# A change to a kernel

A Trainium2 kernel in raw Bass. Each change is traced through the code before it is run; then its result is given, and at the end why.

## The inputs

From the reference program:

~~~python
kernel_name = 'mk_xattn_ffn_d2_seqx_r8_4cc5ed'
~~~

The reference program's inputs, by name, type and shape:

~~~text
x: float32 [32, 128, 128]
ctx_1024: float32 [32, 128, 128]
mask_BxSxS2_ik1: int32 [32, 128, 128]
L0_xattn_Wq: float32 [128, 128]
L0_xattn_Wk: float32 [128, 128]
L0_xattn_Wv: float32 [128, 128]
L0_xattn_Wo: float32 [128, 128]
L0_ffn_W1: float32 [512, 128]
L0_ffn_b1: float32 [512]
L0_ffn_W2: float32 [128, 512]
L0_ffn_b2: float32 [128]
L1_xattn_Wq: float32 [128, 128]
L1_xattn_bq: float32 [128]
L1_xattn_Wk: float32 [32, 128]
L1_xattn_bk: float32 [32]
L1_xattn_Wv: float32 [32, 128]
L1_xattn_bv: float32 [32]
L1_xattn_Wo: float32 [128, 128]
L1_xattn_bo: float32 [128]
L1_xattn_ln_g: float32 [128]
L1_xattn_ln_b: float32 [128]
L1_ffn_wg_red: float32 [16, 128]
L1_ffn_wg: float32 [8, 16]
L1_ffn_w1: float32 [8, 128, 512]
L1_ffn_b1: float32 [8, 512]
L1_ffn_w2: float32 [8, 512, 128]
L1_ffn_b2: float32 [8, 128]
~~~

## The kernel

This version passes the check below. Parts that the changes do not touch are left out, as marked.

~~~python
from contextlib import ExitStack
import numpy as np
import concourse.bass as bass
from concourse import mybir
ALU = mybir.AluOpType
ACT = mybir.ActivationFunctionType
AX = mybir.AxisListType
F32 = mybir.dt.float32
BF16 = mybir.dt.bfloat16
F16 = mybir.dt.float16
I32 = mybir.dt.int32
B, S, D = 32, 128, 128
HEADS, DK = 16, 8
KV1 = 4
FF = 512
FC = FF // 128
EXPERTS, GATE = 8, 16
QUARTERS = 4
HQ = HEADS // QUARTERS
PAIR = 2 * S
PAIRS = B // 2
BODY = 6
AHEAD = 8
START = -4
EARLY = 6
NB = (B - AHEAD) // BODY
# ... lines 27 to 34 stand in the diff
SCALE = float(1.0 / np.sqrt(np.float32(DK)))
MASKED = -float(2.0 ** 100)
LN_EPS = 1e-5
RW = 2 * D + 4
SCORE_AT, TOKEN_AT = 2 * D, 2 * D + 1
TOKENS = B * S
# ... lines 41 to 43 left out
TURNS = 3
BIG_ROUND = 12582912.0
def build(nc, a, out):
    ctx = ExitStack()
    with ctx:
        def sb(name, shape, dt=F32):
            return ctx.enter_context(nc.sbuf_tensor(name, shape, dt))
        sems = {}
        def sem(name):
            if name not in sems:
                sems[name] = ctx.enter_context(nc.semaphore(name))
# ... lines 55 to 63 stand in the diff
        HEADED = bank[5][:, 0:HEADS * HALF]
        QK = bank[6]
        OUTT, OUTP = bank[7][:, 0:128], bank[7][:, 128:256]
        XR = sb("XR", [128, B, RW])
        X = XR[:, :, D:2 * D]
        eye = sb("eye", [128, 128])
        eyeb = sb("eyeb", [128, 128], BF16)
        ones = sb("ones", [128, 128])
        warm = sb("warm", [128, 1])
        negI = sb("negI", [128, 128], BF16)
        upper = sb("upper", [128, 128], BF16)
        cosT = sb("cosT", [128, 128])
        sinT = sb("sinT", [128, 128])
# ... lines 77 to 95 left out
        mask = sb("mask", [128, BODY, 128], BF16)
# ... lines 97 to 101 left out
        xnT = sb("xnT", [128, PAIR])
        shift = sb("shift", [128, 2])
        rotA = [sb(f"rotA{i}", [128, PAIR]) for i in range(2)]
        rotB = [sb(f"rotB{i}", [128, PAIR]) for i in range(2)]
# ... lines 106 to 118 stand in the diff
        onorm = sb("onorm", [128, 128])
        ostat = sb("ostat", [128, 6])
# ... lines 121 to 128 left out
        fxnT = sb("fxnT", [128, 2, PAIR])
        hT = sb("hT", [128, 2, FC, PAIR])
        qred = sb("qred", [128, 2])
        qgam = sb("qgam", [128, 2])
        def carve(tile, *widths):
            flat = tile[:].rearrange("p h s -> p (h s)").bitcast(F32)
# ... lines 135 to 149 stand in the diff
        wgn = sb("wgn", [EXPERTS, 3])
        wgs = sb("wgs", [EXPERTS, 2, GATE])
# ... lines 152 to 155 left out
        spent = P32[:].rearrange("p c n -> p (c n)")
# ... lines 157 to 162 left out
        order = sb("order", [128, B])
        sloti = sb("sloti", [128, B], I32)
# ... lines 165 to 170 stand in the diff
        base = sb("base", [1, BLOCKS], I32)
        ends = sb("ends", [1, EXPERTS], I32)
        expert = sb("expert", [1, BLOCKS], I32)
        before = sb("before", [128, 128], BF16)
        onesb = sb("onesb", [128, 128], BF16)
        rows_d = nc.dram_tensor("expert_rows", [(EXPERTS + 1) * REGION, RW], F32, kind="Internal").ap()
        xd = a["x"].rearrange("b s d -> s b d")
        maskd = a["mask"].rearrange("b q k -> q b k")
        ctxd = a["ctxT"]
# ... lines 180 to 186 stand in the diff
            (W1Q[:], a["W1Q"]), (W1K[:], a["W1K"]), (W1V[:], a["W1V"]), (W1O[:], a["W1O"]),
            (cols[:, 0:4], a["cols"]),
# ... lines 189 to 197 left out
            (M1[:], a["M1"].rearrange("e p n -> p e n")),
            (M2[:], a["M2"].rearrange("e (c p) n -> p e c n", p=128)),
# ... lines 200 to 205 stand in the diff
            step(t, t % BODY)
        def run_early(step, p):
            if isinstance(p, int) and p >= PAIRS - EARLY:
                run(step, p - (PAIRS - EARLY) - AHEAD)
        def body_loop(eng, step, first=-AHEAD):
            for t in range(first, BODY):
# ... lines 212 to 226 left out
        def is_batch(t):
            return not isinstance(t, int) or 0 <= t < B
# ... lines 229 to 232 left out
        def turn(k):
            return k // 2 % 3
        def turns(k):
            return body["i"] + k // BODY + 1
# ... lines 237 to 249 left out
        def _(sp):
# ... lines 251 to 256 left out
            def attention(L):
                T0, P0 = L * B, L * PAIRS
                n_kv = (HEADS, KV1)[L]
                def known(value):
                    return value if isinstance(value, int) else sp.snap(value)
                def load_ctx(k):
                    p, b = pair(k), turn(k)
                    if is_pair(p):
                        read, column = known(p + P0 - 2), known(p * PAIR)
                        sp.wait_ge(sem("v_projected"), count(read))
                        sp.dma_start(ctxT[b][:], ctxd[:, bass.ds(column, PAIR)]).then_inc(sem(f"ctx_loaded{L}{b}"), 16)
                def load_adj(k):
                    p, b = pair(k), turn(k)
                    if is_pair(p):
                        made, row = known(p - 2), known(p * 2)
                        sp.wait_ge(sem("mask_made"), count(made))
                        sp.dma_start(adj[b][:], maskd[:, bass.ds(row, 2), :]).then_inc(sem(f"adj_loaded{b}"), 16)
# ... lines 274 to 297 stand in the diff
                        stack_q(j + 4)
                    else:
# ... lines 300 to 306 left out
            for t in range(-AHEAD, START):
                run(step, t)
                if t == -AHEAD + 1:
                    for dst, src in other_loads:
                        sp.dma_start(dst, src).then_inc(sem("weights_loaded"), 16)
# ... lines 312 to 317 stand in the diff
            sp.wait_ge(sem("zeros_set"), 1)
            sp.dma_start(rows_d[0:DUMMIES * 128, 0:2 * D].rearrange("(n p) w -> p n w", p=128),
                         zero.unsqueeze(1).broadcast_to([128, DUMMIES, 2 * D])).then_inc(sem("rows_blank"), 16)
            sp.dma_start(rows_d[0:DUMMIES * 128, 2 * D:RW], a["tails"][0:DUMMIES * 128]).then_inc(sem("rows_blank"), 16)
            sp.dma_start(blank[:, :, 2 * D:RW], a["tails"][DUMMIES * 128:].rearrange("(e p) w -> p e w", p=128)
                         ).then_inc(sem("tails_loaded"), 16)
            body_loop(sp, attention(1))
            sp.wait_ge(sem("tails_loaded"), 16)
            sp.wait_ge(sem("ends_ready"), 1)
            for e in range(EXPERTS):
                row = sp.value_load(ends[0:1, e:e + 1], min_val=0, max_val=(EXPERTS + 1) * REGION - 128)
                sp.dma_start(rows_d[bass.ds(row, 128), :], blank[:, e, :]).then_inc(sem("rows_blank"), 16)
# ... lines 330 to 342 left out
            rows = {}
# ... lines 344 to 354 left out
        def _(pe):
# ... lines 356 to 364 left out
            def attention(L):
                T0, P0 = L * B, L * PAIRS
                n_kv = (HEADS, KV1)[L]
                m = n_kv * DK
                NORM = (2, 4)[L]
                WQ, WK, WV, WO = ((W0[:, 0, :], W0[:, 2, :], W0[:, 4, :], W0[:, 5, :]) if L == 0 else
                                  (W1Q[:], W1K[:], W1V[:], W1O[:]))
                def xn_transposes(k, t):
                    p = pair(k)
                    if is_pair(p):
# ... lines 375 to 377 left out
                        for b in range(2):
                            mm = nc.tensor.transpose(XNT[:, b * S:(b + 1) * S], xn[:, b, :], eye[:])
                        mm.then_inc(sem("xn_transposed"), 1)
                def project_q(k, half):
                    p = pair(k)
                    if is_pair(p) and half <= 1 - L:
# ... lines 384 to 389 left out
                        mm = nc.tensor.matmul(QK[:, half * PAIR:(half + 1) * PAIR], W0[:, 1, :] if half else WQ, xnT[:],
# ... lines 391 to 393 left out
                def project_k(k, half):
                    p, b = pair(k), turn(k)
                    if is_pair(p) and half <= 1 - L:
# ... lines 397 to 402 left out
                        mm = nc.tensor.matmul(QK[0:m, half * PAIR:(half + 1) * PAIR], W0[:, 3, :] if half else WK, ctxT[b][:],
                                              start=True, stop=True)
                        if half == 1 - L:
                            mm.then_inc(sem("k_projected"), 1)
                def project_v(k, t):
                    p, b = pair(k), turn(k)
                    if is_pair(p):
# ... lines 410 to 412 left out
                        headed_seen(t - 1)
                        for h in range(2):
# ... lines 415 to 480 stand in the diff
                        pe.wait_ge(sem("outs_ready"), t + T0 + 1)
                        headed_seen(t - 1)
                        if k % 2 == 0:
                            pe.wait_ge(sem("v_ready"), pairs_before(pair(k + 4)) + P0 + 1)
                        else:
                            pe.wait_ge(sem("xnT_ready"), pairs_before(pair(k + 7)) + P0 + 1)
                        for n in range(2):
                            mm = nc.tensor.transpose(HEADED[:, n * 128:(n + 1) * 128], outs[:, n, :], eye[:])
                        mm.then_inc(sem("headed"), 1)
                def max_transpose(t):
                    pe.wait_ge(sem("attn_added"), count((t + T0) - 3))
# ... lines 492 to 498 stand in the diff
                        if L == 0:
                            pe.wait_ge(sem("out_norm0"), 2 * t + 2)
                        else:
                            pe.wait_ge(sem("out_centred"), t + 1)
                        pe.wait_ge(sem("outT_ready"), count(t + T0))
                        nc.tensor.transpose(OUTT, (onorm if L == 0 else oln)[:], eye[:]).then_inc(sem("out_transposed"), 1)
                def out_project(t):
                    if is_batch(t):
                        if is_batch(t + 3):
                            pe.wait_ge(sem("negmaxT_ready"), t + T0 + 4)
                        pe.wait_ge(sem("outT_ready"), t + T0 + 1)
                        mm = nc.tensor.matmul(OUTP, oT[:], WO, start=True, stop=True)
                        mm.then_inc(sem("out_projected"), 1)
                def project(j, half):
                    if j % 2 == 0:
                        project_q(j + 6, half)
                    else:
# ... lines 516 to 535 stand in the diff
                        xn_transposes(j + 7, t)
                    out_project(t - 2)
                return step
            def ffn(early):
                def transposes(p, b):
                    if is_pair(p):
                        pe.wait_ge(sem("f_xn_ready"), 2 * p + 2)
                        pe.wait_ge(sem("f_xnT_ready"), count(p - 1))
                        for h in range(2):
                            mm = nc.tensor.transpose(bank[b][:, h * S:(h + 1) * S], fxn[:, b, h, :], eye[:])
                        mm.then_inc(sem("f_transposed"), 1)
                def up(p, b):
                    if is_pair(p):
                        pe.wait_ge(sem("f_xnT_ready"), p + 1)
                        for c in range(FC):
                            if c % 2 == 0:
                                pe.wait_ge(sem("f_relu"), count(FC * (p - 1) + c + 2))
                            mm = nc.tensor.matmul(bank[2 + c // 2][:, c % 2 * PAIR:(c % 2 + 1) * PAIR], F1[:, c * 128:(c + 1) * 128],
# ... lines 554 to 556 left out
                def down(p, b):
                    pe.wait_ge(sem("f_relu"), FC * (p + 1))
                    for h in range(2):
                        pe.wait_ge(sem("f_added"), count(2 * p + h - 1))
                        for c in range(FC):
                            mm = nc.tensor.matmul(bank[(4, 7)[h]][:, 0:128], hT[:, b, c, h * S:(h + 1) * S], F2[:, c, :],
# ... lines 563 to 575 left out
            def gate():
                G = B // 4
                def transposes(g):
# ... lines 579 to 581 left out
                    for h in range(4):
                        mm = nc.tensor.transpose(bank[g % 2][:, h * S:(h + 1) * S], XR[:, 4 * g + h, 0:D], eye[:])
# ... lines 584 to 624 left out
            def experts():
                def step(j, r, turn):
# ... lines 627 to 639 left out
                    if not isinstance(j, int) or 0 <= j < BLOCKS:
# ... lines 641 to 645 left out
                        for c in range(FC):
                            mm = nc.tensor.matmul(bank[4 + r][:, 0:D], bhT[r][:, c * 128:(c + 1) * 128],
# ... lines 648 to 664 left out
        def _(act):
            act.wait_ge(sem("ones_set"), 1)
            nc.scalar.activation(warm[:], ones[:, 0:1], ACT.Exp).then_inc(sem("warm"), 1)
            def attention(L):
                T0, P0 = L * B, L * PAIRS
# ... lines 670 to 675 left out
                def whole(k, which):
                    p = pair(k)
                    if is_pair(p):
                        m = (128, KV1 * DK)[which]
                        nm = "qk"[which]
                        act.wait_ge(sem(f"{nm}_projected"), p + P0 + 1)
                        act.wait_ge(sem(f"{nm}_pieces"), count(3 * (p + P0)))
                        nc.scalar.activation(full[which][0:m, :], QK[0:m, 0:PAIR], ACT.Identity, bias=cols[0:m, which:which + 1]
                                             ).then_inc(sem(f"{nm}_full"), 1)
                def high(k, which):
                    p = pair(k)
                    if is_pair(p):
                        m = 128 if L == 0 or which == 0 else KV1 * DK
                        nm = "qk"[which]
                        act.wait_ge(sem(f"{nm}_full"), p + P0 + 1)
                        act.wait_ge(sem(f"{nm}_stacked{L}{turn(k - 2)}"), count(16 * SLOTS * turns(k - 2)))
                        nc.scalar.copy(piece[which][0:m, 0, :], full[which][0:m, :]).then_inc(sem(f"{nm}_high"), 1)
                def values(k):
                    p = pair(k)
                    if is_pair(p):
                        n_kv = (HEADS, KV1)[L]
# ... lines 697 to 713 stand in the diff
                    if is_batch(t):
                        act.wait_ge(sem("negmax_transposed"), t + T0 + 1)
# ... lines 716 to 722 stand in the diff
                        act.wait_ge(sem("out_projected"), count(t + T0))
                        if L == 0:
                            nc.scalar.copy(oT[:], OUTT).then_inc(sem("outT_ready"), 1)
                        else:
                            nc.scalar.activation(oT[:], OUTT, ACT.Identity, bias=cols[:, 3:4], scale=cols[:, 2:3]
                                                 ).then_inc(sem("outT_ready"), 1)
                def normalise(k):
                    p = pair(k)
                    if is_pair(p):
                        act.wait_ge(sem("shifted"), 2 * (p + P0) + 2)
                        act.wait_ge(sem("xn_transposed"), count(p + P0))
                        for i in range(2):
                            x = X[:, 2 * p + i, :] if isinstance(p, int) else X[:, bass.ds(p * 2 + i, 1), :].rearrange("p o d -> p (o d)")
# ... lines 736 to 749 stand in the diff
                        if j % 2 == 0:
# ... lines 751 to 760 stand in the diff
            def ffn(early):
                def evac_xnT(p, b):
                    if is_pair(p):
                        act.wait_ge(sem("f_transposed"), p + 1)
                        act.wait_ge(sem("f_up"), count(2 * (p - 1)))
                        nc.scalar.copy(fxnT[:, b, :], bank[b][:, 0:PAIR]).then_inc(sem("f_xnT_ready"), 1)
                def relus(p, b):
                    if is_pair(p):
                        for c in range(FC):
# ... lines 770 to 781 left out
            def gate():
                G = B // 4
                def normalise(g):
                    t = 4 * g + 3
                    nc.scalar.activation(XR[:, t, 0:D], X[:, t, :], ACT.Identity, bias=mshift[:, t:t + 1], scale=mrstd[:, t:t + 1]
                                         ).then_inc(sem("m_xn_act"), 1)
# ... lines 788 to 829 left out
        def _(pool):
# ... lines 831 to 833 left out
            nc.gpsimd.memset(blank[:], 0.0).then_inc(sem("zeros_set"), 1)
            pool.wait_ge(sem("powers_set"), 3)
            pool.wait_ge(sem("zeros_set"), 1)
# ... lines 837 to 845 left out
            def attention(L):
                T0, P0 = L * B, L * PAIRS
                def whole(k, which):
                    p = pair(k)
                    if is_pair(p):
                        nm = "qk"[which]
# ... lines 852 to 854 left out
                def cut(k, which):
                    p = pair(k)
                    if is_pair(p):
                        nm = "qk"[which]
# ... lines 859 to 883 left out
                def step(t, j):
                    k, which = (j + 4, 1) if j % 2 == 0 else (j + 5, 0)
# ... lines 886 to 889 left out
                    cut(k, which)
# ... lines 891 to 895 left out
                return step
# ... lines 897 to 903 stand in the diff
            nc.gpsimd.tensor_tensor(wgn[:, 1:2], wgn[:, 0:1], powers[0:EXPERTS, 4:5], ALU.pow).then_inc(sem("gate_norm"), 1)
# ... lines 905 to 909 left out
            def ffn_bias(p):
                if is_pair(p):
                    pool.wait_ge(sem("f_xn_ready"), 2 * p + 2)
                    x = X[:, 2 * p:2 * p + 2, :] if isinstance(p, int) else X[:, bass.ds(p * 2, 2), :]
                    nc.gpsimd.tensor_tensor(x, x, rowsb[:, 2:3, :].broadcast_to([128, 2, 128]), ALU.add).then_inc(sem("f_biased"), 1)
# ... lines 915 to 952 left out
        def _(dve):
# ... lines 954 to 958 left out
            heads = Vc[:].rearrange("p b (h e) -> p (b h) e", e=VCOL)
# ... lines 960 to 976 left out
            def attention(L):
                T0, P0 = L * B, L * PAIRS
                n_kv = (HEADS, KV1)[L]
# ... lines 980 to 989 left out
                def rotate(k, which):
# ... lines 991 to 993 left out
                    nm = "qk"[which]
                    dve.wait_ge(sem(f"{nm}_projected"), p + P0 + 1)
                    dve.wait_ge(sem(f"{nm}_full"), count(p + P0))
                    for tab, dst, off in ((cosT, rotA, 0), (sinT, rotB, PAIR)):
                        ins = nc.vector.tensor_tensor(
                            dst[which][:].rearrange("p (b s) -> p b s", b=2),
                            QK[:, off:off + PAIR].rearrange("p (b s) -> p b s", b=2),
                            tab[:].unsqueeze(1).broadcast_to([128, 2, 128]), ALU.mult)
                        ins.then_inc(sem(f"{nm}_rotated"), 1)
                def values(k):
                    p, j = pair(k), k % BODY
# ... lines 1005 to 1011 stand in the diff
                        nc.vector.tensor_tensor(v, src, bias, ALU.add).then_inc(sem("v_ready"), 1)
                def make_mask(k):
                    p = pair(k)
# ... lines 1015 to 1043 stand in the diff
                        dve.wait_ge(sem("headed"), t + T0 + 1)
                        nc.vector.reciprocal(rden[:], headed[:, :, DK:VW].rearrange("p h o -> p (h o)")).then_inc(sem(f"out_norm{L}"), 1)
                def norm_out(t):
                    if is_batch(t):
                        if L == 0:
                            dve.wait_ge(sem("out_transposed"), count(t + T0))
                        dve.wait_ge(sem(f"out_norm{L}"), NORM * t + 1)
                        nc.vector.tensor_tensor(onorm[:].rearrange("p (h d) -> p h d", d=DK), headed[:, :, 0:DK],
                                                rden[:].unsqueeze(2).broadcast_to([128, HEADS, DK]), ALU.mult).then_inc(sem(f"out_norm{L}"), 1)
# ... lines 1053 to 1080 left out
                def step(t, j):
# ... lines 1082 to 1084 left out
                    maxima(t + 2, 0, j + 2)
                    if L:
                        centre_out(t - 2)
                    if j % 2 == 0:
                        x_stats(j + 8)
# ... lines 1090 to 1105 stand in the diff
                        out_stats(t - 1)
                return step
            def ffn(early):
# ... lines 1109 to 1115 left out
                def normalise(p, b):
                    if is_pair(p):
                        dve.wait_ge(sem("f_transposed"), count(p - 1))
                        norm_apply("f_xn_ready", p, 2, x_of(p), fmv[:, b], frstd[:, b], lambda i: fxn[:, b, i, :])
# ... lines 1120 to 1223 left out
            def experts():
# ... lines 1225 to 1243 left out
                nc.vector.tensor_tensor(brest[:], M2b[:], bpieces[:], ALU.subtract).then_inc(sem("bias_cut"), 1)
                dve.wait_ge(sem("bias_cut"), 6)
                nc.vector.tensor_copy(bpieces[32:64], brest[32:64]).then_inc(sem("bias_cut"), 1)
                nc.vector.tensor_copy(bpieces[64:96], brest[64:96]).then_inc(sem("bias_cut"), 1)
                dve.wait_ge(sem("bias_cut"), 8)
                nc.vector.tensor_tensor(brest[64:96], brest[64:96], bpieces[64:96], ALU.subtract).then_inc(sem("bias_cut"), 1)
                dve.wait_ge(sem("bias_cut"), 9)
                nc.vector.tensor_copy(bpieces[64:96], brest[64:96]).then_inc(sem("biases_cut"), 1)
                block_loop(dve, step, -2, BLOCKS)
            step = attention(0)
# ... lines 1254 to 1260 stand in the diff
            dve.wait_ge(sem("weights_loaded"), LOADED)
            dve.wait_ge(sem("zeros_set"), 1)
# ... lines 1263 to 1267 left out
            for i, w in enumerate(FW):
                dve.wait_ge(sem("abs_total"), i + 1)
                nc.vector.tensor_scalar(qgam[:, i:i + 1], bank[i][:, 0:1], 1.0 / (FF * D), 1e-5, ALU.mult, ALU.add).then_inc(sem(f"quant{i}"), 1)
# ... lines 1271 to 1289 left out
            nc.vector.tensor_copy(wgT[:], bank[2][0:GATE, 0:EXPERTS]).then_inc(sem("gate_unitT"), 1)
# ... lines 1291 to 1295 left out
            experts()
def rope_tables():
# ... lines 1298 to 1309 stand in the diff
def by_packed_head():
    order = np.empty(HEADS, np.int64)
# ... lines 1312 to 1326 stand in the diff
    cosT, sinT = rope_tables()
    cols = np.zeros((128, 4), np.float32)
    cols[:, 0] = g["L1_xattn_bq"][order]
    cols[0:32, 1] = g["L1_xattn_bk"][order1]
    cols[:, 2] = g["L1_xattn_ln_g"][packed]
    cols[:, 3] = g["L1_xattn_ln_b"][packed]
    arrays = {
        "x": g["x"], "ctxT": g["ctx_1024"].reshape(B * S, D).T, "mask": g["mask_BxSxS2_ik1"],
# ... lines 1335 to 1341 left out
        "F1": g["L0_ffn_W1"].T, "F1b": g["L0_ffn_b1"].reshape(FC, 128).T, "F2": g["L0_ffn_W2"].T,
        "WG": g["L1_ffn_wg_red"].T, "wg": g["L1_ffn_wg"],
        "rank": (EXPERTS - np.arange(EXPERTS)).astype(np.float32),
        "M1": g["L1_ffn_w1"], "M1b": g["L1_ffn_b1"].reshape(EXPERTS, FC, 128).transpose(2, 0, 1), "M2": g["L1_ffn_w2"], "M2b": g["L1_ffn_b2"],
    }
    blanks = (DUMMIES + EXPERTS) * 128
    tails = np.zeros((blanks, RW - 2 * D), np.float32)
# ... lines 1349 to 1355 stand in the diff
    for name, v in arrays.items():
        v = np.ascontiguousarray(v)
        feeds[f"in_{name}"] = v
        aps[name] = nc.dram_tensor(f"in_{name}", v.shape, mybir.dt.from_np(v.dtype), kind="ExternalInput").ap()
    out = nc.dram_tensor("out_0", (TOKENS + (DUMMIES + EXPERTS) * 128, D), F32, kind="ExternalOutput").ap()
    build(nc, aps, out)
    r = run_bass_kernel_spmd(nc, [feeds], core_ids=[0])
    return r.results[0]["out_0"][0:TOKENS].reshape(B, S, D)
~~~

## The check

Each version is built for the chip and then run in the instruction-level simulator with its race detector on. The run must end, and the outputs must be finite and agree with the reference within bounds. A version can fail by a data race, a semaphore race, a deadlock, NaN or inf, wrong values, a read of memory that it has not written, or a refusal by the build. The simulator fills memory that was never written with NaN and refuses most reads of bytes that still belong to an earlier tile.

## Change 1, to the kernel above

~~~diff
--- before.py
+++ after.py
@@ -27,8 +27,9 @@
 QSLOT = (0, 0, 1, 0, 1, 2)
 KSLOT = (0, 1, 0, 2, 1, 0)
 SLOTS = len(QSLOT)
-TERMS = 96
-ROWS = TERMS + 3
+STRIDE = 8
+MAXROW = SLOTS
+TILE = 64
 VW = DK + 1
 VCOL = 32
 HALF = VCOL // 2
@@ -55,9 +56,10 @@
             return sems[name]
         def count(value):
             return max(value, 0) if isinstance(value, int) else value
-        bank = [ctx.enter_context(nc.psum_tensor(f"bank{i}", [128, 512], F32)) for i in range(8)]
-        SCORE = bank[0:2]
-        SCORET = bank[2:4]
+        SCORE = ctx.enter_context(nc.psum_tensor("score", [128, 2, 512], F32))
+        SCORET = ctx.enter_context(nc.psum_tensor("scoreT", [128, 2, 512], F32))
+        bank = [SCORE[:, 0, :], SCORE[:, 1, :], SCORET[:, 0, :], SCORET[:, 1, :]]
+        bank += [ctx.enter_context(nc.psum_tensor(f"bank{i}", [128, 512], F32)) for i in range(4, 8)]
         PVOUT = bank[4]
         MAXT = bank[7][:, 256:320].bitcast(BF16)
         XNT, VAL = bank[5][:, 0:PAIR], bank[5][:, PAIR:2 * PAIR]
@@ -106,13 +108,13 @@
         full = [sb(f"full{i}", [128, PAIR]) for i in range(2)]
         rest = [sb(f"rest{i}", [128, PAIR]) for i in range(2)]
         piece = [sb(f"piece{i}", [128, 3, PAIR], BF16) for i in range(2)]
-        Qs = [sb(f"Qs{i}", [128, HEADS, PAIR], BF16) for i in range(3)]
-        Ks = [sb(f"Ks{i}", [128, HEADS, PAIR], BF16) for i in range(3)]
+        Qs = [sb(f"Qs{i}", [128, HEADS // 2, PAIR], BF16) for i in range(3)]
+        Ks = [sb(f"Ks{i}", [128, HEADS // 2, PAIR], BF16) for i in range(3)]
         Vc = sb("Vc", [128, BODY, HEADS * VCOL])
-        negmax = sb("negmax", [128, 2, HEADS])
-        negrest = sb("negrest", [128, HEADS])
-        negp = sb("negp", [128, 8, HEADS], BF16)
-        negpT = [sb(f"negpT{i}", [3 * HEADS, 128], BF16) for i in range(2)]
+        negmax = sb("negmax", [128, 2, 2, HEADS // 2])
+        negrest = sb("negrest", [128, 2, HEADS // 2])
+        negp = sb("negp", [128, 2, DK, HEADS // 2], BF16)
+        negpT = [sb(f"negpT{i}", [128, 128], BF16) for i in range(2)]
         P32 = sb("P32", [128, QUARTERS, 512])
         outs = sb("outs", [128, 2, 128])
         rden = sb("rden", [128, HEADS])
@@ -135,15 +137,18 @@
             ends_ = np.cumsum(widths)
             assert ends_[-1] <= flat.shape[1]
             return [flat[:, int(e - w):int(e)] for e, w in zip(ends_, widths)]
-        *W1e, mxT0 = carve(Qs[0], FF, FF, FF, 512)
-        mxT1, brest, bpieces = carve(Qs[1], 512, EXPERTS * 128, EXPERTS * 64)
+        W1e = [sb(f"W1e{i}", [128, FF])[:] for i in range(TURNS)]
+        bhT = [sb(f"bhT{i}", [128, FF])[:] for i in range(TURNS)]
+        XA = [sb(f"XA{i}", [128, D])[:] for i in range(TURNS)]
+        XB = [sb(f"XB{i}", [128, RW - D])[:] for i in range(TURNS)]
+        bxT = [sb(f"bxT{i}", [128, 128])[:] for i in range(TURNS)]
+        by = [sb(f"by{i}", [128, D + 1])[:] for i in range(TURNS)]
+        mxT0, mxT1 = carve(Qs[0], 512, 512)
+        brest, = carve(Qs[1], EXPERTS * 128)
+        bpieces, *b1e = carve(Qs[2], EXPERTS * 64, *[FC] * TURNS)
         brest = brest[0:96, :].rearrange("p (e n) -> p e n", e=EXPERTS)
         bpieces = bpieces[0:96, :].bitcast(BF16).rearrange("p (e n) -> p e n", e=EXPERTS)
         thrice = sb("thrice", [96, 128], BF16)
-        bhT = carve(Ks[0], FF, FF, FF)
-        views = carve(Ks[1], *[D] * TURNS, *[RW - D] * TURNS, *[128] * TURNS, *[D + 1] * TURNS)
-        XA, XB, bxT, by = (views[i * TURNS:(i + 1) * TURNS] for i in range(4))
-        b1e = carve(Ks[2], *[FC] * TURNS)
         mxT = [mxT0, mxT1]
         xrT = [sb(f"xrT{i}", [GATE, 512]) for i in range(2)]
         wgT = sb("wgT", [GATE, EXPERTS])
@@ -165,6 +170,7 @@
         first = sb("first", [128, 3, EXPERTS + 1])
         blank = sb("blank", [128, EXPERTS, RW])
         zero = blank[:, 0, 0:2 * D]
+        nothing = blank[:, 0, 0:PAIR // 2].bitcast(BF16)
         blk = sb("blk", [1, BLOCKS])
         steps = sb("steps", [1, EXPERTS])
         place = sb("place", [1, 3, BLOCKS])
@@ -180,7 +186,6 @@
         first_loads = [
             (eye[:], a["eye"]), (W0[:], a["W0"].rearrange("n e m -> e n m")), (cosT[:], a["cosT"]), (sinT[:], a["sinT"]),
         ]
-        first_loads += [(Ks[i][TERMS:ROWS], a["ones"]) for i in range(3)]
         other_loads = [
             (F1[:], a["F1"]), (F2[:], a["F2"].rearrange("(c p) n -> p c n", p=128)), (wgr[:], a["wg"]),
             (eyeb[:], a["eyeb"]), (negI[:], a["negI"]), (upper[:], a["upper"]),
@@ -200,6 +205,8 @@
         ]
         X_CHUNKS = 4
         FIRST_LOADED, LOADED, EXPERTS_LOADED = 16 * len(first_loads), 16 * len(other_loads), 16 * len(expert_loads)
+        def rows_of(stack, s):
+            return stack[s:s + 15 * STRIDE + 1:STRIDE]
         body = {}
         def run(step, t):
             body["i"] = t // BODY
@@ -274,24 +281,25 @@
                 def stack_q(k):
                     p, b = pair(k), turn(k)
                     if is_pair(p):
-                        read, cut = known(8 * (p + P0 - 2)), known(3 * (p + P0) + 3)
+                        read, cut = known(4 * (p + P0 - 2)), known(3 * (p + P0) + 3)
                         sp.wait_ge(sem("scoresT_ready"), count(read))
                         sp.wait_ge(sem("q_pieces"), cut)
                         for s in range(SLOTS):
-                            sp.dma_start(Qs[b][s * DK:(s + 1) * DK, :, :],
+                            sp.dma_start(rows_of(Qs[b], s),
                                          piece[0][:, QSLOT[s], :]).then_inc(sem(f"q_stacked{L}{b}"), 16)
+                        sp.dma_start(rows_of(Qs[b], MAXROW), nothing).then_inc(sem(f"q_stacked{L}{b}"), 16)
                 def stack_k(k):
                     p, b = pair(k), turn(k)
                     if is_pair(p):
                         cut = known(3 * (p + P0) + 3)
                         sp.wait_ge(sem("k_pieces"), cut)
                         for s in range(SLOTS):
-                            sp.dma_start(Ks[b][s * DK:(s + 1) * DK, 0:n_kv, :],
+                            sp.dma_start(rows_of(Ks[b], s)[:, 0:n_kv // 2, :],
                                          piece[1][0:n_kv * DK, KSLOT[s], :]).then_inc(sem(f"k_stacked{L}{b}"), 16)
                 def max_rows(t, k):
                     if is_batch(t):
                         sp.wait_ge(sem("negmaxT_ready"), t + T0 + 1)
-                        sp.dma_start(Qs[turn(k)][TERMS:ROWS, :, k % 2 * S:(k % 2 + 1) * S],
+                        sp.dma_start(rows_of(Qs[turn(k)], MAXROW)[:, :, k % 2 * S:(k % 2 + 1) * S],
                                      negpT[k % 2][:]).then_inc(sem(f"max_rows{L}{k % 2}"), 16)
                 def step(t, j):
                     if j % 2 == 0:
@@ -312,6 +320,7 @@
                     for c in range(1, X_CHUNKS):
                         load_x_chunk(c)
             sp.wait_ge(sem("stacks_cleared"), 6)
+            sp.wait_ge(sem("zeros_set"), 1)
             body_loop(sp, step, START)
             for dst, src in expert_loads:
                 sp.dma_start(dst, src).then_inc(sem("experts_loaded"), 16)
@@ -415,66 +424,75 @@
                             o = VAL[:, h * 128:h * 128 + m]
                             mm = nc.tensor.matmul(o, ctxT[b][:, h * S:(h + 1) * S], WV, start=True, stop=True)
                         mm.then_inc(sem("v_projected"), 1)
-                def scores(t, c, k):
+                def masks(out, of_stationary, of_moving):
+                    for r, c in ((1, 0), (0, 1), (0, 0), (1, 1)):
+                        rows = slice(r * TILE, (r + 1) * TILE)
+                        nc.tensor.matmul(out[:, c, :].rearrange("p (h n) -> p h n", h=HQ), of_stationary[rows, :],
+                                         of_moving[rows, :].unsqueeze(1).broadcast_to([TILE, HQ, 128]),
+                                         start=(r != c), stop=False, skip_group_check=True)
+                def scores(t, half, k):
                     if not is_batch(t):
                         return
                     pb, tb = turn(k), k % 2
-                    if c == 0:
-                        pe.wait_ge(sem(f"q_stacked{L}{pb}"), 16 * SLOTS * turns(k))
+                    if half == 0:
+                        pe.wait_ge(sem(f"q_stacked{L}{pb}"), 16 * (SLOTS + 1) * turns(k))
                         pe.wait_ge(sem(f"k_stacked{L}{pb}"), 16 * SLOTS * turns(k))
                         if L:
                             pe.wait_ge(sem("mask_made"), pair(k) + 1)
-                    pe.wait_ge(sem("maxima"), count(4 * (t + T0) + c - 1))
-                    o = SCORE[c % 2]
+                    pe.wait_ge(sem("maxima"), count(2 * (t + T0) + half))
                     if L:
-                        nc.tensor.matmul(o[:].rearrange("p (h k) -> p h k", h=HQ), negI[:],
-                                         mask[:, k % BODY, :].unsqueeze(1).broadcast_to([128, HQ, 128]),
-                                         start=True, stop=False, skip_group_check=True)
+                        masks(SCORE, negI, mask[:, k % BODY, :])
                     for i in range(HQ):
-                        h = c * HQ + i
-                        kv = h if L == 0 else c
-                        mm = nc.tensor.matmul(o[:, i * 128:(i + 1) * 128], Qs[pb][0:TERMS, h, tb * S:(tb + 1) * S],
-                                              Ks[pb][0:TERMS, kv, tb * S:(tb + 1) * S],
-                                              start=(L == 0), stop=True, skip_group_check=bool(L))
+                        h = half * HQ + i
+                        kv = h if L == 0 else half
+                        for r in range(2):
+                            rows = slice(r * TILE, (r + 1) * TILE)
+                            mm = nc.tensor.matmul(SCORE[:, r, i * 128:(i + 1) * 128], Qs[pb][rows, h, tb * S:(tb + 1) * S],
+                                                  Ks[pb][rows, kv, tb * S:(tb + 1) * S],
+                                                  start=(L == 0), stop=True, skip_group_check=bool(L))
                     mm.then_inc(sem("scores_ready"), 1)
-                def scoresT(t, c, k):
+                def scoresT(t, half, k):
                     if not is_batch(t):
                         return
                     pb, tb = turn(k), k % 2
-                    if c == 0:
+                    if half == 0:
                         pe.wait_ge(sem(f"max_rows{L}{tb}"), 16 * (pair(k) + 1))
-                    pe.wait_ge(sem("exp_done"), count(4 * (t + T0) + c - 1))
-                    o = SCORET[c % 2]
+                    pe.wait_ge(sem("exp_done"), count(2 * (t + T0) + half))
                     if L:
-                        nc.tensor.matmul(o[:].rearrange("p (h q) -> p h q", h=HQ), mask[:, k % BODY, :],
-                                         negI[:].unsqueeze(1).broadcast_to([128, HQ, 128]),
-                                         start=True, stop=False, skip_group_check=True)
-                        mm = nc.tensor.matmul(o[:].rearrange("p (h q) -> p h q", h=HQ), Ks[pb][0:ROWS, c, tb * S:(tb + 1) * S],
-                                              Qs[pb][0:ROWS, c * HQ:(c + 1) * HQ, tb * S:(tb + 1) * S],
-                                              start=False, stop=True, skip_group_check=True)
+                        masks(SCORET, mask[:, k % BODY, :], negI)
+                        for r in range(2):
+                            rows = slice(r * TILE, (r + 1) * TILE)
+                            mm = nc.tensor.matmul(SCORET[:, r, :].rearrange("p (h q) -> p h q", h=HQ),
+                                                  Ks[pb][rows, half, tb * S:(tb + 1) * S],
+                                                  Qs[pb][rows, half * HQ:(half + 1) * HQ, tb * S:(tb + 1) * S],
+                                                  start=False, stop=True, skip_group_check=True)
                     else:
                         for i in range(HQ):
-                            h = c * HQ + i
-                            mm = nc.tensor.matmul(o[:, i * 128:(i + 1) * 128], Ks[pb][0:ROWS, h, tb * S:(tb + 1) * S],
-                                                  Qs[pb][0:ROWS, h, tb * S:(tb + 1) * S], start=True, stop=True)
+                            h = half * HQ + i
+                            for r in range(2):
+                                rows = slice(r * TILE, (r + 1) * TILE)
+                                mm = nc.tensor.matmul(SCORET[:, r, i * 128:(i + 1) * 128], Ks[pb][rows, h, tb * S:(tb + 1) * S],
+                                                      Qs[pb][rows, h, tb * S:(tb + 1) * S], start=True, stop=True)
                     mm.then_inc(sem("scoresT_ready"), 1)
                 def pairs_before(p):
                     return min(p, PAIRS - 1) if isinstance(p, int) else p
                 def headed_seen(t):
                     if not isinstance(t, int) or t >= 0:
                         pe.wait_ge(sem(f"out_norm{L}"), NORM * t + 2)
-                def pv(t, c, k):
+                def pv(t, half, k):
                     if not is_batch(t):
                         return
-                    if c == 0:
+                    if half == 0:
                         pe.wait_ge(sem("outs_ready"), count(t + T0))
                         pe.wait_ge(sem("v_ready"), (pair(k) + P0) + 1)
-                    pe.wait_ge(sem("exp_done"), 4 * (t + T0) + c + 1)
-                    for i in range(HQ):
-                        at = (packed_head(c, i) if L == 0 else c) * VCOL - c % 2 * HALF
-                        mm = nc.tensor.matmul(PVOUT[VCOL * i:VCOL * (i + 1), c // 2 * 128:(c // 2 + 1) * 128],
-                                              Vc[:, k % BODY, at:at + VCOL], P32[:, c, i * 128:(i + 1) * 128],
-                                              start=(c % 2 == 0), stop=(c % 2 == 1))
+                    pe.wait_ge(sem("exp_done"), 2 * (t + T0) + half + 1)
+                    for r in range(2):
+                        c = half * 2 + r
+                        for i in range(HQ):
+                            at = (packed_head(c, i) if L == 0 else c) * VCOL - r * HALF
+                            mm = nc.tensor.matmul(PVOUT[VCOL * i:VCOL * (i + 1), half * 128:(half + 1) * 128],
+                                                  Vc[:, k % BODY, at:at + VCOL], P32[:, c, i * 128:(i + 1) * 128],
+                                                  start=(r == 0), stop=(r == 1))
                     mm.then_inc(sem("pv_done"), 1)
                 def regroup(t, k):
                     if is_batch(t):
@@ -492,7 +510,7 @@
                     if is_batch(t):
                         pe.wait_ge(sem("negmax_split"), 4 * (t + T0) + 4)
                         pe.wait_ge(sem("negmaxT_ready"), count(t + T0))
-                        nc.tensor.transpose(MAXT, negp[:].rearrange("p c h -> p (c h)"),
+                        nc.tensor.transpose(MAXT, negp[:].rearrange("p r d h -> p (r d h)"),
                                             eyeb[:]).then_inc(sem("negmax_transposed"), 1)
                 def out_transpose(t):
                     if is_batch(t):
@@ -516,20 +534,16 @@
                         project_k(j + 5, half)
                 def step(t, j):
                     scores(t + 2, 0, j + 2)
+                    pv(t - 1, 1, j - 1)
                     scoresT(t, 0, j)
-                    for c in range(QUARTERS):
-                        pv(t - 1, c, j - 1)
                     project(j, 0)
+                    regroup(t - 1, j - 1)
+                    project(j, 1)
+                    max_transpose(t + 1)
+                    scores(t + 2, 1, j + 2)
+                    pv(t, 0, j)
+                    out_transpose(t - 2)
                     scoresT(t, 1, j)
-                    scores(t + 2, 1, j + 2)
-                    project(j, 1)
-                    scoresT(t, 2, j)
-                    max_transpose(t + 1)
-                    regroup(t - 1, j - 1)
-                    scores(t + 2, 2, j + 2)
-                    scoresT(t, 3, j)
-                    out_transpose(t - 2)
-                    scores(t + 2, 3, j + 2)
                     if j % 2 == 0:
                         project_v(j + 4, t)
                     else:
@@ -697,17 +711,17 @@
                         src = VAL.rearrange("p (b n) -> p b n", b=2)[:, :, 0:n_kv * DK]
                         j = k % BODY
                         act.wait_ge(sem("v_projected"), p + P0 + 1)
-                        act.wait_ge(sem("pv_done"), count(8 * (p + P0) - 16))
+                        act.wait_ge(sem("pv_done"), count(4 * (p + P0) - 8))
                         nc.scalar.copy(Vc[:, j:j + 2, 0:n_kv * VCOL].rearrange("p b (h e) -> p b h e", e=VCOL)[:, :, :, 0:DK],
                                        src.rearrange("p b (h d) -> p b h d", d=DK)).then_inc(sem("v_ready"), 1)
-                def exps(t, c):
-                    if is_batch(t):
-                        act.wait_ge(sem("scoresT_ready"), 4 * (t + T0) + c + 1)
-                        act.wait_ge(sem("pv_done"), count(4 * (t + T0) + c - 3))
-                        nc.scalar.activation(P32[:, c, :], SCORET[c % 2][:], ACT.Exp, scale=SCALE).then_inc(sem("exp_done"), 1)
+                def exps(t, half):
+                    if is_batch(t):
+                        act.wait_ge(sem("scoresT_ready"), 2 * (t + T0) + half + 1)
+                        act.wait_ge(sem("pv_done"), count(2 * (t + T0) + half - 1))
+                        nc.scalar.activation(P32[:, half * 2:half * 2 + 2, :], SCORET[:], ACT.Exp, scale=SCALE).then_inc(sem("exp_done"), 1)
                 def evac_outs(t):
                     if is_batch(t):
-                        act.wait_ge(sem("pv_done"), 4 * (t + T0) + 4)
+                        act.wait_ge(sem("pv_done"), 2 * (t + T0) + 2)
                         act.wait_ge(sem("headed"), count(t + T0))
                         nc.scalar.copy(outs[:].rearrange("p c q -> p (c q)"), PVOUT[:, 0:256]).then_inc(sem("outs_ready"), 1)
                 def evac_max(t, k):
@@ -716,7 +730,7 @@
                         if is_batch(t - 3):
                             act.wait_ge(sem("out_transposed"), (t + T0) - 2)
                         act.wait_ge(sem(f"max_rows{L}{k % 2}"), count(16 * pair(k)))
-                        nc.scalar.copy(negpT[k % 2][:], MAXT[0:3 * HEADS, :]).then_inc(sem("negmaxT_ready"), 1)
+                        nc.scalar.copy(negpT[k % 2][:], MAXT).then_inc(sem("negmaxT_ready"), 1)
                 def evac_out(t):
                     if is_batch(t):
                         act.wait_ge(sem("out_transposed"), t + T0 + 1)
@@ -736,14 +750,12 @@
                             nc.scalar.activation(xn[:, i, :], x, ACT.Identity, bias=shift[:, i:i + 1], scale=rstd[:, i:i + 1]
                                                  ).then_inc(sem("xn_ready"), 1)
                 def step(t, j):
+                    evac_outs(t - 1)
                     exps(t, 0)
-                    evac_outs(t - 1)
                     if j % 2 == 0:
                         high(j + 4, 1)
                     else:
                         high(j + 5, 0)
-                        normalise(j + 7)
-                    exps(t, 1)
                     evac_max(t + 1, j + 1)
                     evac_out(t - 2)
                     if L:
@@ -751,10 +763,11 @@
                             whole(j + 6, 0)
                         else:
                             whole(j + 5, 1)
-                    exps(t, 2)
+                    exps(t, 1)
+                    if j % 2 == 1:
+                        normalise(j + 7)
                     if L == 0 and j % 2 == 0:
                         values(j + 4)
-                    exps(t, 3)
                     if j % 2 == 1:
                         evac_xnT(j + 7)
                 return step
@@ -897,7 +910,7 @@
             step = attention(0)
             run(step, -AHEAD)
             for i in range(3):
-                nc.gpsimd.memset(Qs[i][0:TERMS], 0.0).then_inc(sem("stacks_cleared"), 1)
+                nc.gpsimd.memset(Qs[i][:], 0.0).then_inc(sem("stacks_cleared"), 1)
             for t in range(-AHEAD + 1, START):
                 run(step, t)
             pool.wait_ge(sem("gate_unit"), 2)
@@ -1005,7 +1018,7 @@
                     if is_pair(p):
                         m = n_kv * DK
                         dve.wait_ge(sem("v_projected"), p + P0 + 1)
-                        dve.wait_ge(sem("pv_done"), count(8 * (p + P0) - 16))
+                        dve.wait_ge(sem("pv_done"), count(4 * (p + P0) - 8))
                         v = Vc[:, j:j + 2, 0:n_kv * VCOL].rearrange("p b (h e) -> p b h e", e=VCOL)[:, :, :, 0:DK]
                         bias = rowsb[:, 0, 0:m].rearrange("p (h d) -> p h d", d=DK).unsqueeze(1).broadcast_to([128, 2, n_kv, DK])
                         src = VAL.rearrange("p (b n) -> p b n", b=2)[:, :, 0:m].rearrange("p b (h d) -> p b h d", d=DK)
@@ -1015,29 +1028,30 @@
                     if not is_pair(p):
                         return
                     dve.wait_ge(sem(f"adj_loaded{turn(k)}"), 16 * turns(k))
-                    dve.wait_ge(sem("scoresT_ready"), count(8 * (p + P0) - 16))
+                    dve.wait_ge(sem("scoresT_ready"), count(4 * (p + P0) - 8))
                     for i in range(2):
                         ins = nc.vector.scalar_tensor_tensor(mask[:, (k + i) % BODY, :], adj[turn(k)][:, i, :], 0.0, upper[:],
                                                              ALU.is_equal, ALU.max)
                     ins.then_inc(sem("mask_made"), 1)
-                def maxima(t, c, k):
-                    if is_batch(t):
-                        dve.wait_ge(sem("scores_ready"), 4 * (t + T0) + c + 1)
-                        nc.vector.tensor_reduce(negmax[:, k % 2, c * HQ:(c + 1) * HQ], SCORE[c % 2][:].rearrange("p (h k) -> p h k", h=HQ),
+                def maxima(t, half, k):
+                    if is_batch(t):
+                        dve.wait_ge(sem("scores_ready"), 2 * (t + T0) + half + 1)
+                        nc.vector.tensor_reduce(negmax[:, k % 2, :, half * HQ:(half + 1) * HQ],
+                                                SCORE[:].rearrange("p r (h k) -> p r h k", h=HQ),
                                                 AX.X, ALU.max, negate=True).then_inc(sem("maxima"), 1)
                 def split_max_high(t, k):
                     if is_batch(t):
-                        dve.wait_ge(sem("maxima"), 4 * (t + T0) + 4)
+                        dve.wait_ge(sem("maxima"), 2 * (t + T0) + 2)
                         dve.wait_ge(sem("negmax_transposed"), count(t + T0))
-                        nc.vector.tensor_copy(negp[:, 0, :], negmax[:, k % 2, :]).then_inc(sem("negmax_split"), 1)
+                        nc.vector.tensor_copy(negp[:, :, 0, :], negmax[:, k % 2]).then_inc(sem("negmax_split"), 1)
                 def split_max_rest(t, k):
                     if is_batch(t):
                         dve.wait_ge(sem("negmax_split"), 4 * (t + T0) + 1)
-                        nm = negmax[:, k % 2, :]
-                        nc.vector.tensor_tensor(negrest[:], nm, negp[:, 0, :], ALU.subtract).then_inc(sem("negmax_split"), 1)
-                        nc.vector.tensor_tensor(negp[:, 1, :], nm, negp[:, 0, :], ALU.subtract).then_inc(sem("negmax_split"), 1)
+                        nm = negmax[:, k % 2]
+                        nc.vector.tensor_tensor(negrest[:], nm, negp[:, :, 0, :], ALU.subtract).then_inc(sem("negmax_split"), 1)
+                        nc.vector.tensor_tensor(negp[:, :, 1, :], nm, negp[:, :, 0, :], ALU.subtract).then_inc(sem("negmax_split"), 1)
                         dve.wait_ge(sem("negmax_split"), 4 * (t + T0) + 3)
-                        nc.vector.tensor_tensor(negp[:, 2, :], negrest[:], negp[:, 1, :], ALU.subtract).then_inc(sem("negmax_split"), 1)
+                        nc.vector.tensor_tensor(negp[:, :, 2, :], negrest[:], negp[:, :, 1, :], ALU.subtract).then_inc(sem("negmax_split"), 1)
                 headed = HEADED.rearrange("p (h e) -> p h e", e=HALF)
                 def denominators(t):
                     if is_batch(t):
@@ -1090,16 +1104,14 @@
                     elif L:
                         values(j + 3)
                         make_mask(j + 3)
-                    maxima(t + 2, 1, j + 2)
+                    denominators(t - 1)
+                    norm_out(t - 1)
                     if L == 0:
                         if j % 2 == 0:
                             rotate(j + 6, 0)
                         else:
                             rotate(j + 5, 1)
-                    denominators(t - 1)
-                    norm_out(t - 1)
-                    maxima(t + 2, 2, j + 2)
-                    maxima(t + 2, 3, j + 2)
+                    maxima(t + 2, 1, j + 2)
                     if L:
                         tile_stats(t - 3)
                     if L:
@@ -1254,7 +1266,7 @@
             dve.wait_ge(sem("x_loaded0"), 16)
             run(step, -AHEAD)
             for i in range(3):
-                nc.vector.memset(Ks[i][0:TERMS], 0.0).then_inc(sem("stacks_cleared"), 1)
+                nc.vector.memset(Ks[i][:], 1.0).then_inc(sem("stacks_cleared"), 1)
             dve.wait_ge(sem("first_loaded"), FIRST_LOADED)
             for t in range(-AHEAD + 1, START):
                 run(step, t)
@@ -1298,12 +1310,12 @@
     inv = (1.0 / np.power(np.float32(10000.0), np.arange(0, DK, 2, dtype=np.float32) / np.float32(DK))).astype(np.float32)
     f = np.outer(np.arange(S, dtype=np.float32), inv).astype(np.float32)
     c, s = np.cos(f).astype(np.float32), np.sin(f).astype(np.float32)
-    cosT = np.zeros((DK, HEADS, S), np.float32)
-    sinT = np.zeros((DK, HEADS, S), np.float32)
+    cosT = np.zeros((2, DK, HEADS // 2, S), np.float32)
+    sinT = np.zeros((2, DK, HEADS // 2, S), np.float32)
     for i in range(DK // 2):
-        cosT[2 * i] = cosT[2 * i + 1] = c[:, i]
-        sinT[2 * i] = -s[:, i]
-        sinT[2 * i + 1] = s[:, i]
+        cosT[:, 2 * i] = cosT[:, 2 * i + 1] = c[:, i]
+        sinT[:, 2 * i] = -s[:, i]
+        sinT[:, 2 * i + 1] = s[:, i]
     return cosT.reshape(128, S), sinT.reshape(128, S)
 def packed_head(c, i):
     return c // 2 * 2 * HQ + i * 2 + c % 2
@@ -1312,15 +1324,15 @@
     for h in range(HEADS):
         order[packed_head(h // HQ, h % HQ)] = h
     return (order[:, None] * DK + np.arange(DK)).reshape(-1)
-def by_component(heads):
-    return np.arange(heads * DK).reshape(heads, DK).T.reshape(-1)
+def by_tile(heads):
+    return np.arange(heads * DK).reshape(2, 2, heads // QUARTERS, DK).transpose(1, 3, 0, 2).reshape(-1)
 def kernel(**inputs):
     import ml_dtypes
     import concourse.bacc as bacc
     from concourse.bass_utils import run_bass_kernel_spmd
     g = {k: np.asarray(v) for k, v in inputs.items()}
-    order = by_component(HEADS)
-    order1 = by_component(KV1)
+    order = by_tile(HEADS)
+    order1 = by_tile(KV1)
     swap = order ^ 1
     packed = by_packed_head()
     wq, wk = g["L0_xattn_Wq"], g["L0_xattn_Wk"]
@@ -1349,7 +1361,6 @@
     tails[:, TOKEN_AT - 2 * D] = (TOKENS + np.arange(blanks, dtype=np.int32)).view(np.float32)
     arrays["tails"] = tails
     arrays["before"] = np.triu(np.ones((128, 128)), 1).astype(ml_dtypes.bfloat16)
-    arrays["ones"] = np.ones((ROWS - TERMS, HEADS, PAIR), ml_dtypes.bfloat16)
     arrays["blk"] = np.arange(BLOCKS, dtype=np.float32)
     nc = bacc.Bacc("TRN2", target_bir_lowering=False, num_devices=1)
     feeds, aps = {}, {}
~~~

### Trace

1. Hunks in order.
- Constants: TERMS/ROWS go; STRIDE=8, MAXROW=6 and TILE=64 come.
- PSUM: SCORE and SCORET become two-bank tensors; `bank[0..3]` are views of them.
- SBUF: Qs/Ks shrink to [128, 8, 256]; negmax, negrest, negp and negpT are reshaped; the expert buffers leave the Ks carve.
- `nothing` is a bf16 view of `blank`; `rows_of` strides partitions by 8; the `ones` loads go.
- SP: stacks use strided rows, `stack_q` issues a seventh DMA on `q_stacked{L}{b}`, and a `zeros_set` wait is added.
- PE: scores, scoresT and pv run per half, scores and scoresT over two 64-row tiles; `masks` is new and the step is reordered.
- ACT and DVE: exps and maxima run per half, with new counts and orders.
- Memsets cover all of Qs (0) and Ks (1.0). On the host: tables, `by_tile`, and `ones` removed.

2. Do the carves fit? Qs[i] holds 8*256 bf16 = 1024 fp32 per partition. Qs[0] needs 512+512 = 1024, Qs[1] needs 8*128 = 1024, Qs[2] needs 512+12 = 524. All pass the assert. Halving six stacks frees 6*4096 = 24576 B. The new buffers take 3*4*(512+512+128+132+128+129) = 18492 B. Space shrinks.

3. Does the row layout agree? `by_tile(16)` gives axes (r, d, half, i), so row = 64r + 8d + 4half + i and head = 8half + 4r + i = c*4+i with c = 2half+r. The stack destination [16, 8, 256] takes the 128 source rows in that order: stack row 64r+8d+s, column index 4half+i. `by_tile(4)` gives row 16r+2d+half, and the destination is [16, 2, 256]. In L=1, `kv = half` under tile r selects kv head 2half+r = c. PV uses c and `r * HALF`, matching the old c%2. The layout holds.

4. Max rows: negp flattens as (r, d, h), so MAXT row 64r+8d+h goes to stack row 64r+8d+6, index h. Pieces sit at d=0..2; d=3..7 must be zero. The full negp was already read by the old transpose, but its initialiser lies in left-out lines. Ks row 6 is 1.0 by memset. Row 7 has Qs 0 and Ks 1.0, contributing nothing.

5. Scores now read row 6 as well. Is it zero then? `sp.dma_start(rows_of(Qs[b], MAXROW), nothing)` clears it for each pair, and PE waits `16 * (SLOTS + 1) * turns(k)` = 112 on turn 1, which is all seven DMAs. `max_rows` follows `negmaxT_ready`, hence both maxima of that batch and both its score halves; the pair's other batch has other columns. `nothing` is 128 fp32 = 256 bf16 columns of `blank`, zeroed before `zeros_set`, which SP now waits for. Tails only go to columns 2D and up.

6. Buffer reuse: pair p overwrites the stack of p-3. `4 * (p + P0 - 2)` covers pairs through p-3, four scoresT each. For p=3 it is 4, which is exactly pair 0. V and mask use 4p-8: batches through 2p-5, matching six slots. These counts are right.

7. Slot semaphore users: `q_stacked{L}{b}` now gains 7*16 = 112 per turn. Which waits use it? PE's was updated. ACT's `high` is printed and no hunk alters it: `act.wait_ge(sem(f"{nm}_stacked{L}{turn(k - 2)}"), count(16 * SLOTS * turns(k - 2)))`. For q, that is 96 per turn while the increments are 112.

8. By hand for pair 1 (k=2): `turns(0)` = 1, so the wait is for 96. SP has issued seven DMAs for pair 0, six reading piece[0] and one reading `nothing`, all adding 16 to the same semaphore with no wait between. The Trainium skill's DMA page says completion is not FIFO per issuing engine, and that counts from DMAs in flight on one semaphore can fill in for an earlier one. So 96 may be met by 0..5, or by a mix including the seventh while one reader of piece[0] is unfinished. Different increments can meet this wait.

9. Later turns widen it. Turn 2 waits for 192, previous total 112, so 80 of the current 112. Turn 3: 288-224 = 64. Turn 4: 384-336 = 48. Turn 5: 480-448 = 32. At 48, even in-order completion leaves s=3 outstanding; it has QSLOT 0, precisely the slot that `nc.scalar.copy(piece[which][0:m, 0, :], ...)` overwrites. That is a write under an unfinished read.

10. Does anything else order `high(k,0)` after the stack of pair k-2? It also waits `q_full`, which follows projection and rotation, not the DMAs. PE consumes that stack at step k-4 while `high` runs at step k-5, so PE's full wait comes later. Pool's cut waits are left out, but `high` is not shown waiting on Pool after those DMAs. The k side still has six DMAs and 96, so it is exact.

11. Step order for deadlock: `scores(t+2,0)` needs maxima(t+1,1), issued in DVE step t-1. `scoresT(t,0)` needs exp(t-1,1) and the max rows made in step t-1. `pv(t,0)` needs evac_outs(t-1), which needs pv(t-1,1), earlier on PE. exps(t,1) follows evac_max(t+1), which needs max_transpose(t+1), before scoresT(t,1) on PE. No cycle appears.

12. `masks` writes bank 0 from row tiles 1 and then 0. The PSUM page warns of collisions between row tiles. The order (1,0), (0,1), (0,0), (1,1) puts a same-tile 512-column matmul between the two users of each bank, and matmuls finish in program order, so overlap looks avoided. It belongs to layer 1 and is met later anyway.

13. Legality: 64-row operands start at 0 or 64, each output stays in one bank, ACT and DVE read fp32 PSUM, and the transpose writes bf16 of even length. No refusal seen.

14. Weighing: layout, counts and space hold. The stale 96-per-turn wait against 112-per-turn increments is met in layer 0, at pair 1. The forecast is a semaphore race on `q_stacked` at ACT's wait; its consequence, a data race on piece[0], is the alternative report, since the overwrite comes right after that wait.

Verdict before the run: it fails with a semaphore race (chance of passing: 9 in 100).

### Result

The version failed with a semaphore race.

~~~text
SemaphoreRace: Activation (I-6378) waits for semaphore $113 q_stacked00 >= 96, which can be met by SP (I-87) (incremented it to 16), SP (I-88) (incremented it to 32), SP (I-89) (incremented it to 48), SP (I-90) (incremented it to 64), SP (I-91) (incremented it to 80), SP (I-92) (incremented it to 96) and also by SP (I-88) (incremented it to 32), SP (I-89) (incremented it to 48), SP (I-90) (incremented it to 64), SP (I-91) (incremented it to 80), SP (I-92) (incremented it to 96), SP (I-93) (incremented it to 112): on hardware the wait may pass after either.
~~~

## Trying a fix

Trace steps 7 and 8 found this fault. I-6378 is the wait for `q_stacked00` in ACT's `high`; its 96 is met by SP's I-87 to I-92, or by I-88 to I-93 with the seventh stack DMA standing in for I-87. The wait needs 112 per turn for q and 96 for k.

~~~diff
--- before.py
+++ after.py
@@ -703,5 +703,5 @@
                         nm = "qk"[which]
                         act.wait_ge(sem(f"{nm}_full"), p + P0 + 1)
-                        act.wait_ge(sem(f"{nm}_stacked{L}{turn(k - 2)}"), count(16 * SLOTS * turns(k - 2)))
+                        act.wait_ge(sem(f"{nm}_stacked{L}{turn(k - 2)}"), count(16 * (SLOTS + 1 - which) * turns(k - 2)))
                         nc.scalar.copy(piece[which][0:m, 0, :], full[which][0:m, :]).then_inc(sem(f"{nm}_high"), 1)
                 def values(k):
~~~

With `which` 0 the wait counts 112 per turn, all seven DMAs, the total PE already uses; with `which` 1 it stays 96. Both are exact, so no other DMA can fill in and `piece[0]` is free when overwritten. The seventh DMA waits on nothing of ACT's, so no cycle appears. The left-out Pool lines might hold another q count, and layer 1, with `masks` and its row tiles, was hidden by this early stop. Passing is still the likelier end. Chance of passing: 72 in 100.

The patched version failed with a data race.

~~~text
PsumBankConflict: PSUM bank conflict (core 0): PE WRITE(score) and the earlier PE WRITE(score) both use PSUM bank 0, partitions 0-31, and nothing orders them: the earlier instruction is PE instruction #2064 and engine PE is only synchronized with PE instructions through #2061. PSUM collision: two Tensor Engine matmuls from different row tiles (stationary operands at SBUF partitions 64 and 0, tiling mode 64x128) write the same PSUM bank quadrant (partitions 0-127 and 0-127) without ordering. The PE array runs different row tiles of one tiling mode concurrently; on trn2 this is NRT error 1004 (PSUM_COLLISION) at 4 or more fp32 columns per matmul and silently wrong sums at 1-2 columns. Order the two with a semaphore wait, or put them on different banks. (neuron-cc's scheduler fences such pairs, in a pass concourse does not run; Tile serializes the accesses to each PSUM bank.)
[cut]
~~~

### A second try, on top of the first

The run no longer reports `q_stacked00`: the first fault is gone, and one that it hid shows, on which trace step 12 judged wrongly. Two PE writes to `score`, bank 0, come from row tiles at partitions 64 and 0; the earlier is #2064, and PE is ordered with itself only through #2061. Only `masks` sends both row tiles to one bank: for `SCORE[:, 0, :]`, (1, 0) and then (0, 0). The (0, 1) matmul between them is no semaphore wait. `masks(SCORET, ...)` does the same, and bank 1 has (0, 1) and (1, 1). The message is cut. A repair can take the split out of one bank, or add waits or an explicit drain. One 128-row matmul per bank forms the same sum without a second row tile, as the kernel before the change did; the 64-row score matmuls keep r in bank r.

~~~diff
--- before.py
+++ after.py
@@ -426,9 +426,8 @@
                         mm.then_inc(sem("v_projected"), 1)
                 def masks(out, of_stationary, of_moving):
-                    for r, c in ((1, 0), (0, 1), (0, 0), (1, 1)):
-                        rows = slice(r * TILE, (r + 1) * TILE)
-                        nc.tensor.matmul(out[:, c, :].rearrange("p (h n) -> p h n", h=HQ), of_stationary[rows, :],
-                                         of_moving[rows, :].unsqueeze(1).broadcast_to([TILE, HQ, 128]),
-                                         start=(r != c), stop=False, skip_group_check=True)
+                    for c in range(2):
+                        nc.tensor.matmul(out[:, c, :].rearrange("p (h n) -> p h n", h=HQ), of_stationary[0:128, :],
+                                         of_moving[0:128, :].unsqueeze(1).broadcast_to([128, HQ, 128]),
+                                         start=True, stop=False, skip_group_check=True)
                 def scores(t, half, k):
                     if not is_batch(t):
~~~

Each bank now gets one full-height mask matmul with `start=True`, then 64-row matmuls of one tile that add to it, so no two row tiles of one mode share a bank. The mask values and every semaphore count stay. The risk is that a full-height write followed by a 64-row write is also held unordered, though the message speaks of one tiling mode, or that layer 1 or the left-out expert lines hide a third fault. Passing is likelier. Chance of passing: 77 in 100.

The patched version passed the check.

The run confirms the two patches together: no report remains, though the patched version was not run on a chip. They cure both faults. Given up is the row split of the mask matmuls only; the 64-row score tiles stay. The first try's "waits on nothing of ACT's" is false: `stack_q` waits for `scoresT_ready`, and PE's `scoresT` waits for ACT's `exp_done`. That chain belongs to earlier pairs, so no cycle follows. No other printed place needs mending.

## Why change 1 failed

Where DMAs in flight add 16 each and a wait for at least a count needs some of them, an increment that it did not count is safe only when it is ordered after the wait or after the increments that the wait counted. SP issues the `nothing` DMA with no wait after the six copies, so its increment was neither. The Trainium skill's DMA page gives the physical ground: DMAs in flight on one semaphore can fill in for each other. In the kernel before the change six increments matched `16 * SLOTS`.

A chip could be harmed (not run): the copy may change slot 0 under an unfinished read. By turn 4 the threshold is 384 against 336 earlier increments, so three of seven DMAs suffice even in issue order, while s=3 still reads slot 0.

The second fault has its own rule, from the Trainium skill's PSUM page: different row tiles may not write one PSUM bank at the same time, and software must order them. Queue order on PE does not. Before the change each mask matmul used all 128 rows, and each score matmul started at row 0, so these matmuls had no second row tile.

The trace in hindsight. The forecast was right, and by the true cause. Step 7 decided it, setting 96 per turn against 112; step 8 describes the mix that the message prints, and step 9's 80, 64, 48 and 32 recount correctly.

Step 12 did not hold. It named the row-tile hazard in `masks` and closed it with "overlap looks avoided", resting on the matmul in between and on program order. The run after the first try reported that pair as a PSUM bank conflict: no printed wait stands between the four matmuls. The patched version lacks the pattern, since its `masks` uses full 128-row operands.

Step 13 is loose in saying that ACT reads fp32 PSUM: `nc.scalar.copy(negpT[k % 2][:], MAXT)` reads the bf16 `MAXT`. The PSUM page allows a read of any dtype, so its conclusion stands. Step 4 left the zero in `negp` rows d=3..7 to left-out lines, and step 10 left Pool's cut waits there; the passing run reported nothing at either.

To carry over. When a change adds a DMA to a group that increments a shared semaphore, recompute every wait on that semaphore on every engine, including waits in lines the diff does not touch that guard reuse of the DMAs' source. When it splits matmuls into row tiles of one tiling mode, give each row tile its own PSUM bank, or a semaphore wait or an explicit drain; a matmul of that mode placed between two tiles orders nothing.
